# A change to a kernel

A Trainium2 kernel in raw Bass. Each change is traced through the code before it is run; then its result is given, and at the end why.

## The inputs

From the reference program:

~~~python
kernel_name = 'mk_gnn_preln_d1_gnn_r8_851e41'
_drawn_inputs = setup_inputs
def setup_inputs(seed: int=0):
    np.random.seed(seed)
    _w = jnp.asarray
    def _rec_inputs():
        import jax
        import jax.numpy as jnp
        _gk = jax.random.key(seed)
        x = -0.000202 + 1 * jax.random.normal(jax.random.fold_in(_gk, 1), (12500, 128), jnp.float32)
        src = jax.random.randint(jax.random.fold_in(_gk, 2), (200000,), 0, 12500, jnp.int32)
        dst = jnp.minimum((12500 * jax.random.uniform(jax.random.fold_in(_gk, 3), (200000,)) ** 2.0).astype(jnp.int32), 99999)
        _o = jnp.argsort(dst, stable=True)
        src = src[_o]
        dst = dst[_o]
        edge_attr_64 = 0.000155561 + 1.00019 * jax.random.normal(jax.random.fold_in(_gk, 11), (200000, 64), jnp.float32)
        return (x, src, dst, edge_attr_64)
    x, src, dst, edge_attr_64 = _rec_inputs()
    def _L0_gnn_setup():
        import jax, jax.numpy as jnp
        import numpy as np
        N_NODES, N_EDGES = (6250, 75000)
        NODE_DIM, EDGE_DIM = (128, 64)
        H, HD = (4, 32)
        key = jax.random.key(seed)
        k = jax.random.split(key, 6)
        node_features = jax.random.normal(k[0], (N_NODES, NODE_DIM), jnp.float32)
        edge_indices = jax.random.randint(k[1], (2, N_EDGES), 0, N_NODES, jnp.int32)
        edge_features = jax.random.normal(k[2], (N_EDGES, EDGE_DIM), jnp.float32)
        W_node = jax.random.normal(k[3], (H * HD, NODE_DIM), jnp.float32) / np.sqrt(NODE_DIM).astype(np.float32)
        W_edge = jax.random.normal(k[4], (H * HD, EDGE_DIM), jnp.float32) / np.sqrt(EDGE_DIM).astype(np.float32)
        a = jax.random.normal(k[5], (H, 3 * HD), jnp.float32)
        return {'node_features': node_features, 'edge_indices': edge_indices, 'edge_features': edge_features, 'W_node': W_node, 'W_edge': W_edge, 'a': a}
    _L0_gnn_all = _L0_gnn_setup()
    _L0_gnn_in = {k: v for k, v in _L0_gnn_all.items() if k in ('W_node', 'W_edge', 'a')}
    del _L0_gnn_all
    return {'x': x, 'src': src, 'dst': dst, 'edge_attr_64': edge_attr_64, 'L0_gnn_W_node': _L0_gnn_in['W_node'], 'L0_gnn_W_edge': _L0_gnn_in['W_edge'], 'L0_gnn_a': _L0_gnn_in['a']}
def setup_inputs(seed=0):
    import zlib
    import numpy as np
    out = dict(_drawn_inputs(seed))
    spreads = {}
    factors = {}
    for name, (base, spread) in spreads.items():
        noise = np.random.default_rng([zlib.crc32(name.encode()), seed]).standard_normal(out[name].shape)
        drawn = base * np.exp(spread * noise) if base else spread * noise
        out[name] = jnp.asarray(drawn.astype(out[name].dtype))
    for name, factor in factors.items():
        out[name] = (out[name] * factor).astype(out[name].dtype)
    return out
~~~

## The kernel

This version passes the check below. Parts that the changes do not touch are left out, as marked.

~~~python
import concourse.bass as bass
from concourse import mybir
from contextlib import ExitStack
N_NODES, N_EDGES, NODE_DIM, EDGE_DIM = 12500, 200000, 128, 64
HEADS, HD = 4, 32
P = 128
N_BLOCKS = -(-N_NODES // P)
N_TILES = -(-N_EDGES // P)
TB = -(-(N_TILES + N_BLOCKS - 1) // P)
NS = TB * P
G = 32
GS = G // 2
NG = NS // G
HG = HEADS * G
C = 32
# ... lines 16 to 18 left out
LAST = GS - (NS - (N_TILES + N_BLOCKS - 1))
CG = P // G
ROW = NODE_DIM + HEADS
HC = HD + 2
ACC = HEADS * HC + 1
SPAN = 3
TROW = P + 2
RING = 32
# ... lines 27 to 31 left out
XBUF = 4
DEEP = 4
HALF = 6
PAD_DST = 127 << 8
# ... lines 36 to 38 left out
def gat_kernel(nc, x, src, tiles, tile_ends, ea, w_node, w_edge, a, out):
    f32, bf16, i32, u8 = mybir.dt.float32, mybir.dt.bfloat16, mybir.dt.int32, mybir.dt.uint8
    ALU = mybir.AluOpType
    ACT = mybir.ActivationFunctionType
    X = mybir.AxisListType.X
# ... lines 44 to 49 stand in the diff
        def sb(name, shape, dt):
            return ctx.enter_context(nc.sbuf_tensor(name, shape, dt))
# ... lines 52 to 55 left out
        acc = sb("acc", [P, (N_BLOCKS + SPAN) * ACC], f32)
        acc_b = acc[:, :].rearrange("p (b c) -> p b c", c=ACC)
# ... lines 58 to 66 stand in the diff
        sel = sb("sel", [P, NCH, 2 * P], bf16)
        sel_f = sb("sel_f", [P, 2, P], f32)
        edge_t = sb("edge_t", [P, 2, HEADS, P], f32)
        src_i = sb("src_i", [P, N_TILES], i32)
        rel_s = sb("rel_s", [P, NS], bf16)
        last_s = sb("last_s", [P, NS], bf16)
        block_1h = sb("block_1h", [P, NS], bf16)
        first_ind = sb("first_ind", [P, NG], f32)
# ... lines 75 to 78 left out
        ident_b = sb("ident_b", [P, P], bf16)
        iota = sb("iota", [P, 2 * P], f32)
        pcol = sb("pcol", [P, 1], f32)
# ... lines 82 to 85 left out
        tgt_t = sb("tgt_t", [P, 3 * HEADS, P], bf16)
        tgt_slot = sb("tgt_slot", [P, 3 * HEADS, G], bf16)
        te, zs, z, arg_t, arg, enm, m = (sb(n, [P, HG], f32) for n in ("te", "zs", "z", "arg_t", "arg", "enm", "m"))
        keys, keys_t = (sb(n, [P, C], bf16) for n in ("keys", "keys_t"))
        first_eq, last_eq = (sb(n, [P, C], f32) for n in ("first_eq", "last_eq"))
        same = sb("same", [P, HG + 1], f32)
        rmax, rm1, mx, from_first, from_last = (sb(n, [P, HG], f32) for n in ("rmax", "rm1", "mx", "from_first", "from_last"))
        ends = sb("ends", [P, 2, C], f32)
        ends_t, ends_back, cols = (sb(n, [P, 2 * C], f32) for n in ("ends_t", "ends_back", "cols"))
        chunk_max, chunk_out = (sb(n, [HEADS, 2 * (P + 1)], f32) for n in ("chunk_max", "chunk_out"))
        fcont, mfwd, mbase = (sb(n, [HEADS, P + 1], f32) for n in ("fcont", "mfwd", "mbase"))
        drop = sb("drop", [HEADS, 1], f32)
        drop_diag = sb("drop_diag", [HEADS, HEADS], f32)
        alpha = sb("alpha", [P, HEADS], f32)
        bank = [pb(f"bank{i}", [P, 512]) for i in range(6)]
        ps_oht = pb("ps_oht", [P, GS, P], bf16)
# ... lines 102 to 110 stand in the diff
        tgt = vals_flat[:, 0:N_BLOCKS * HEADS].rearrange("p (b h) -> p b h", h=HEADS)
        in_vals = N_BLOCKS * HEADS
# ... lines 113 to 125 left out
        with ExitStack() as stage:
            def ssem(name):
                return stage.enter_context(nc.semaphore(name))
# ... lines 129 to 131 left out
            WP = NODE_DIM + 2 * HEADS
# ... lines 133 to 141 left out
            node_names = "bn mv std rstd rstd_ps shift hn_pool hn_dve hn_act hn_t_ps hn_t h_ps rows tgt".split()
            n_ = {n: ssem("node_" + n) for n in node_names}
            s_x, s_rows = [ssem(f"x_loaded{q}") for q in range(XBUF)], [ssem(f"rows_stored{q}") for q in range(2)]
# ... lines 145 to 147 left out
            def home(t, first, words):
# ... lines 149 to 155 stand in the diff
            ends_i = home(acc, in_acc, 3 * TB).bitcast(i32).rearrange("p (e c) -> p e c", e=3)
# ... lines 157 to 167 left out
            tile_bytes = tile_words.bitcast(u8).rearrange("p (c x b) -> p c x b", c=TB, b=4)
# ... lines 169 to 175 stand in the diff
            ones_b, less_b = ssb("ones_b", [P, P], bf16), ssb("less_b", [P, P], bf16)
            t13 = ssb("t13", [P, 12, TB], f32)
            span, real, cnt, tot, before, end, slot_block, block, same_block, unit, low, tile_lag = (t13[:, i, :] for i in range(12))
            carry = ssb("carry", [P, TB + 1], f32)
# ... lines 180 to 182 left out
            flag_rows = edge_t[0:2 * TB, 0, :, :].rearrange("r h e -> r (h e)").rearrange("r (s x) -> r s x", x=4)
            b5 = bank[5]
            ps_cols = b5[:, 2 * P:2 * P + NC * TB]
            ps_rstd = ps_oht[:, :, :].rearrange("p s c -> p (s c)").bitcast(f32)[:, 512:512 + DEEP * W].rearrange("p (q w) -> p q w", w=W)
            ps_pair = ps_oht[:, :, :].rearrange("p s c -> p (s c)").bitcast(f32)
            turn_bank = [ps_pair[:, 0:512], ps_pair[:, 512:1024]]
            s_w, s_a, s_amat0, s_wt_ps, s_wp = ssem("weights_loaded"), ssem("a_loaded"), ssem("a_zeroed"), ssem("weights_projected"), ssem("weights_copied")
            s_ends, s_id, s_id0, s_iota, s_set = ssem("ends_loaded"), ssem("ident_made"), ssem("ident_zeroed"), ssem("iota_made"), ssem("tables_set")
            s_dve, s_cnt, s_pre, s_sel, s_cols = ssem("dve_step"), ssem("counts_made"), ssem("prefix_made"), ssem("sel_made"), ssem("slot_columns")
            s_tiles, s_parts, s_last, s_diag, s_bps, s_bout = ssem("tiles_loaded"), ssem("tile_bytes_cast"), ssem("last_made"), ssem("blocks_on_diagonal"), ssem("blocks_spread"), ssem("blocks_out")
            s_slots, s_slots_out, s_brow = ssem("slots_made"), ssem("slots_out"), ssem("block_row_made")
# ... lines 194 to 205 stand in the diff
                @block_.sync
                def _(sp):
# ... lines 208 to 228 left out
                    for t in range(2):
# ... lines 230 to 238 stand in the diff
                        pool.wait_ge(n_["rstd"], g + 1)
                        if g >= 2:
                            pool.wait_ge(n_["hn_t_ps"], g - 1)
                        for w in range(ON_DVE + ON_ACT, W):
                            last = pool.tensor_scalar(hn[g % 2][:, w, :], xg[g % XBUF][:, w, :], mv[:, g % DEEP, w, 0:1], rstd[:, g % DEEP, w:w + 1],
                                                      ALU.subtract, ALU.mult)
                        last.then_inc(n_["hn_pool"], 1)
                    pool.iota(i_iota, pattern=[[1, 2 * P]], base=0, channel_multiplier=0).then_inc(s_iota, 1)
# ... lines 247 to 433 left out
                def _(act):
# ... lines 435 to 438 left out
                    def normalise(g):
# ... lines 440 to 442 left out
                        for w in range(ON_DVE, ON_DVE + ON_ACT):
                            last = S.activation(hn[g % 2][:, w, :], xg[g % XBUF][:, w, :], ACT.Relu, bias=shift[:, g % DEEP, w:w + 1],
# ... lines 445 to 461 left out
                    def weights():
                        act.wait_ge(s_wt_ps, 1)
                        act.wait_ge(s_set, 1)
                        S.copy(w_proj[:, :], bank[4][:, 0:WP])
                        for c in range(4):
                            for half in range(2):
                                r, col = slice(half * EDGE_DIM, (half + 1) * EDGE_DIM), 2 * HEADS * c + half * HEADS
                                last = S.copy(w_eatt[r, c, col:col + HEADS], bank[4][r, 2 * P:2 * P + HEADS])
                        last.then_inc(s_wp, 1)
                    def bytes_of(lo, hi, first):
# ... lines 472 to 478 stand in the diff
                        if kind == "flags":
                            S.copy(flag_rows[:, :, :].rearrange("r s x -> r x s"), v3(turn_bank[j % 2][0:2 * TB, :], P)).then_inc(s_slots_out, 1)
                        else:
                            c0, c1 = QUADS[n]
                            S.copy(SLOT_HOME[kind][:, c0 * P:c1 * P], turn_bank[j % 2][:, 0:(c1 - c0) * P]).then_inc(s_slots_out, 1)
                    def block_row_out(n):
                        c0, c1 = QUADS[n]
# ... lines 486 to 527 left out
                def _(pe):
# ... lines 529 to 549 left out
                    def spread(n):
                        c0, c1 = QUADS[n]
# ... lines 552 to 563 left out
                    def slots_of(j):
                        kind, n = JOBS[j]
                        if j >= 2:
                            pe.wait_ge(s_slots_out, j - 1)
                        if kind == "flags":
                            pe.wait_ge(s_flags, 1)
                            for x4 in range(4):
                                last = T.transpose(turn_bank[j % 2][0:2 * TB, x4 * P:(x4 + 1) * P], chunk_flags[:, :, :, x4].rearrange("p e c -> p (e c)"),
# ... lines 572 to 574 left out
                        if kind == "last":
                            pe.wait_ge(s_last, 1)
                            parts = [last_tile]
# ... lines 578 to 581 left out
                        c0, c1 = QUADS[n]
# ... lines 583 to 592 stand in the diff
                    pe.wait_ge(s_w, 48)
                    pe.wait_ge(s_a, 16 * HEADS)
                    T.transpose(bank[4][:, 0:P], wn, ident[:, :])
                    T.matmul(bank[4][:, P:P + 2 * HEADS], wn, a_mat[:, 0:2 * HEADS], start=True, stop=True)
                    T.matmul(bank[4][:, 2 * P:2 * P + HEADS], we2.rearrange("p a d -> p (a d)"),
                             a_mat[:, 2 * HEADS:], start=True, stop=True).then_inc(s_wt_ps, 1)
                    pe.wait_ge(s_cnt, 1)
                    T.matmul(b5[:, 0:TB], tri, cnt_b[:, :], start=True, stop=True)
# ... lines 601 to 607 left out
                    for k in range(TB):
# ... lines 609 to 611 left out
                        last = T.matmul(col, sel[:, k, 0:P], tile_cols[:, 0, k, :], start=(k == 0), stop=True)
# ... lines 613 to 636 left out
        E_BANK, SLOT_BANK, WORK_BANK = bank[0], bank[1], bank[5]
        SUM_BANK = bank[2:5]
        ps_te, ps_drop = E_BANK[:, 0:3 * HG], E_BANK[:, 3 * HG:3 * HG + HEADS]
        ps_edge = SLOT_BANK[0:G, :]
        ps_turned = SLOT_BANK[:, :].rearrange("p (h s) -> p h s", h=HEADS)
        ps_tgt_slot = SLOT_BANK[:, 0:3 * HEADS * G]
        ps_iota, ps_ex, ps_att, ps_fmax = (WORK_BANK[:, n * P:(n + 1) * P] for n in range(4))
        with ExitStack() as stage:
            def ssem(name):
# ... lines 646 to 655 stand in the diff
                    self.n = n
                    self.use, self.r = n // 2, n % 2
                    self.first = n == 0
                def __add__(self, d):
                    return Group(self.n + d)
            BATCHES = [list(range(t, min(t + SPAN, GS))) for t in range(0, GS, SPAN)]
            NB = len(BATCHES)
            PAIRED = GS // SPAN * SPAN
            s_place = ssem("places_made")
            def weighted(g, a):
                return vals_end if g.n + 1 == NG and a == 0 else vals
            def done_batches(g, a, b):
                return (2 * g.n + a) * NB + b + 1
# ... lines 669 to 676 left out
            def iterations(eng, start, body, finish):
                start(Group(0))
                for n in range(NG):
                    body(Group(n), n > 0, n + 1 < NG, n + 2 < NG)
                finish(Group(NG - 1))
            with nc.Block() as block:
                @block.sync
                def _(sp):
                    def copies(h, batches=range(GS // BATCH)):
# ... lines 686 to 689 left out
                        for b in batches:
# ... lines 691 to 696 left out
                            _, places = nc.values_load_multi_w_load_instructions(
                                place_row[:, n * BATCH:(n + 1) * BATCH], engines=[mybir.EngineType.SP], min_val=0, max_val=RING - 1,
                                skip_runtime_bounds_check_because="the front masks the places with the ring's length less one")
                            if n:
                                sp.wait_ge(s["copied"], 16 * BATCH * n)
                            for q, landed in enumerate(ready):
# ... lines 703 to 708 stand in the diff
                        sp.dma_start(flag_row[:, g.r, :, 0:P], flags.rearrange("e g x -> g e x")[ds(g.n, 1), :, :].broadcast_to((HEADS, 2, P))).then_inc(s_fl[g.r], 16)
                    def load_edges(t):
                        sp.wait_ge(s["edge_ps"], t - 1 if t <= AHEAD else t)
                        sp.dma_start(eattr_of(t).rearrange("p c n -> p (c n)"), ea[t * P:(t + 1) * P, :]).then_inc(eattr_loaded(t)[0], 16)
                    def store_edges(t):
                        sp.wait_ge(s["edge_out"], t + 1)
                        rows = edge_rows[t * G:(t + 1) * G, :].rearrange("(i j) (h e) -> (j h) i e", j=8, h=HEADS)
                        sp.dma_start(rows, edge_out[:, t % 2, :].rearrange("p (i e) -> p i e", e=P)).then_inc(s_er[t % 2], 16)
                    def load_edge_rows(c):
# ... lines 718 to 720 left out
                        if c:
                            sp.wait_ge(s["edge_turned"], c)
# ... lines 723 to 728 stand in the diff
                            if t + 2 <= AHEAD:
                                load_edges(t + 2)
                            store_edges(t)
# ... lines 732 to 737 stand in the diff
                            load_flags(g + 1)
# ... lines 739 to 742 left out
                            load_edges(t + 1)
# ... lines 744 to 749 stand in the diff
                            n = COPY_AT.index(g.n)
                            sp.dma_start(out_g[n, :, :], x_out[n, :, :]).then_inc(s_copied, 16)
                        if g.n == NG - 3:
                            sp.wait_ge(s["edge_ps"], NTG)
                            sp.dma_start(x_again[ADDED], x_out[ADDED, :, :]).then_inc(s_again[ADDED], 16)
                    def finish(g):
                        sp.wait_ge(s["vals"], 2 * g.n)
# ... lines 757 to 763 stand in the diff
                def _(pool):
                    for k in range(FRONT // BLK, NB_TILES):
                        if k >= RING // BLK:
                            i = k - RING // BLK
                            if i % 8 == 0:
                                _, reuse = nc.values_load_multi_w_load_instructions(
                                    reuse_row[:, i + 1:i + 9], engines=[mybir.EngineType.Pool], min_val=16 * BATCH, max_val=16 * NS)
# ... lines 771 to 775 left out
                def _(pe):
                    T = nc.tensor
                    places = {}
                    def slot_targets(g):
# ... lines 780 to 786 left out
                        for c in range(3 * HEADS):
                            last = T.matmul(ps_tgt_slot[:, c * G:(c + 1) * G], tgt_t[0:N_BLOCKS, c, :],
                                            block_1h[0:N_BLOCKS, ds(g.n * G, G)], start=True, stop=True)
                        last.then_inc(s["tgt_slot_ps"], 1)
                    def edge_scores(t, targets_copied, turned_copied):
# ... lines 792 to 798 left out
                        for c in range(4):
                            last = T.matmul(ps_edge, w_eatt[:, c, :], eattr_of(t)[:, c, :], start=(c == 0), stop=(c == 3))
                        last.then_inc(s["edge_ps"], 1)
                    def turn_edges(c, targets_copied):
                        pe.wait_ge(s["tgt_slot"], targets_copied)
                        pe.wait_ge(s["edge_out"], min(CG * c + AHEAD, NTG) if c else AHEAD - 2)
                        pe.wait_ge(s_et, 16 * (c + 1))
                        pe.wait_ge(s["sel_cast"], c + 1)
                        for h in range(HEADS):
# ... lines 808 to 820 stand in the diff
                            pe.wait_ge(s["tgt_slot"], g.n + 1)
                            if not g.first:
                                pe.wait_ge(s["te"], g.n)
                            if g.n >= 2:
# ... lines 825 to 834 stand in the diff
                    def sums(g, a, batches):
                        if 0 in batches:
                            if g.first and a == 0:
                                pe.wait_ge(s_place, 2)
# ... lines 839 to 846 stand in the diff
                            if wide:
# ... lines 848 to 854 stand in the diff
                            last = T.transpose(ps_oht[0:N_BLOCKS, c, :], tgt_parts[:, c // HEADS, :, c % HEADS], ident_b[:, :])
                        last.then_inc(s["tgt_ps"], 1)
                        for t in range(2):
                            edge_scores(t, 0, 0)
# ... lines 859 to 867 stand in the diff
                            edge_scores(t, 1, 1)
                        slot_targets(g + 1)
# ... lines 870 to 877 stand in the diff
                            target_parts(g + 1, 0)
# ... lines 879 to 886 stand in the diff
                        if second:
                            slot_targets(g + 2)
                        if nxt and (g.n + 1) % CG == 0:
                            turn_edges((g.n + 1) // CG, min(g.n + 3, NG))
                        sums(g, 0, range(3, NB))
                    iterations(pe, start, body, lambda g: sums(g, 1, range(LAST // 3)))
                @block.scalar
                def _(act):
                    S = nc.scalar
# ... lines 896 to 900 left out
                    def targets_out(g):
                        act.wait_ge(s["tgt_slot_ps"], g.n + 1)
                        S.copy(tgt_slot[:, :, :].rearrange("p c s -> p (c s)"), ps_tgt_slot).then_inc(s["tgt_slot"], 1)
                    def cast_sel(c):
                        if c:
                            act.wait_ge(s["edge_turned"], c)
                            S.copy(sel_f[:, 0, :], sel[:, c - 1, P:2 * P])
                        S.copy(sel_f[:, 1, :], sel[:, c, 0:P]).then_inc(s["sel_cast"], 1)
                    def turned_out(c):
                        act.wait_ge(s["edge_turned"], c + 1)
# ... lines 911 to 927 stand in the diff
                        act.wait_ge(s["m"], g.n + 1)
                        if not g.first:
                            act.wait_ge(s["vals"], 2 * g.n)
                        S.activation(enm[:, :], m[:, :], ACT.Exp, scale=-1.0).then_inc(s["enm"], 1)
                    def rescale_factor(g):
                        act.wait_ge(s["drop_ps"], g.n + 1)
                        if not g.first:
                            act.wait_ge(s["scaled"], g.n)
                        S.activation(alpha[:, :], ps_drop, ACT.Exp, scale=first_ind[:, ds(g.n, 1)]).then_inc(s["alpha"], 1)
                    def start(g):
                        cast_sel(0)
                        for t in range(2):
                            edge_scores_out(t)
# ... lines 941 to 974 stand in the diff
                    def by_head(t, inner):
                        return t.rearrange("p (h e) -> p h e", e=inner)
                    def slots(g):
                        return ds(g.n * G, G)
# ... lines 979 to 987 stand in the diff
                        V.transpose(keys_t[:, :], keys[:, :]).then_inc(s["keys_t"], 1)
                        dve.wait_ge(s["keys_t"], g.n + 1)
                        V.tensor_tensor(by_head(same[:, 0:P], C)[:, :, 1:C], keys_t[:, 1:C].unsqueeze(1).broadcast_to((P, HEADS, C - 1)),
                                        keys_t[:, 0:C - 1].unsqueeze(1).broadcast_to((P, HEADS, C - 1)), ALU.is_equal).then_inc(s["same"], 1)
# ... lines 992 to 998 stand in the diff
                        dve.wait_ge(s["copied"], (g.n + 1) * (16 * G))
                        pair = (halves[:, 0:2, :, :], halves[:, 2::-2, :, :], halves[:, 1:3, :, :])[g.n % 3]
                        V.tensor_tensor(zs[:, :].rearrange("p (h a s) -> p h a s", h=HEADS, a=2), pair[:, :, :, NODE_DIM:ROW].rearrange("p a s h -> p h a s"),
                                        te[:, :].rearrange("p (h a s) -> p h a s", h=HEADS, a=2), ALU.add).then_inc(s["zs"], 1)
                        dve.wait_ge(s["zs"], g.n + 1)
                        dve.wait_ge(s["edge_t"], g.n // CG + 1)
                        V.tensor_tensor(z[:, :].rearrange("p (h s) -> p h s", h=HEADS), zs[:, :].rearrange("p (h s) -> p h s", h=HEADS),
                                        edge_t[:, g.n // CG % 2, :, g.n % CG * G:(g.n % CG + 1) * G], ALU.add).then_inc(s["z"], 1)
                        dve.wait_ge(s["z"], g.n + 1)
                        V.scalar_tensor_tensor(out=zs[:, :], in0=z[:, :], scalar=0.2, in1=z[:, :], op0=ALU.mult, op1=ALU.max).then_inc(s["lrelu"], 1)
# ... lines 1009 to 1013 left out
                        V.tensor_tensor_scan(ps_fmax, same[:, 0:P], ps_att, 0.0, ALU.mult, ALU.max).then_inc(s["fwd"], 1)
                        dve.wait_ge(s["fwd"], g.n + 1)
                        V.tensor_tensor_scan(rmax[:, ::-1], same[:, P:0:-1], ps_fmax[:, ::-1], 0.0, ALU.mult, ALU.max).then_inc(s["rmax"], 1)
                    def chunk_ends(g):
                        dve.wait_ge(s["rmax"], g.n + 1)
                        V.tensor_copy(ends[:, :, 0:HEADS], by_head(rmax[:, :], C)[:, :, 0:C:C - 1].rearrange("p h e -> p e h")).then_inc(s["ends"], 1)
# ... lines 1020 to 1041 left out
                        V.tensor_tensor(drop[:, :], chunk_max[:, P:P + 1], chunk_out[:, P:P + 1], ALU.subtract).then_inc(s["drop"], 1)
# ... lines 1043 to 1053 left out
                        V.tensor_scalar(drop_diag[:, :], ident[0:HEADS, 0:HEADS], drop[:, 0:1], None, ALU.mult).then_inc(s["drop_diag"], 1)
                        V.tensor_copy(chunk_max[:, P:P + 1], chunk_out[:, 2 * P:2 * P + 1]).then_inc(s["carry"], 1)
# ... lines 1056 to 1087 left out
                        V.tensor_copy(vh[:, :, :, HD], ex).then_inc(s["vals_ex"], 1)
# ... lines 1089 to 1105 left out
                        V.tensor_tensor(a_h, a_h, alpha[:, :].unsqueeze(2).broadcast_to((P, HEADS, HC)), ALU.mult).then_inc(s["scaled"], 1)
                    def adds(g, a, count=GS):
# ... lines 1108 to 1110 left out
                        for b, slots_of in enumerate(BATCHES):
# ... lines 1112 to 1115 left out
                            else:
                                dve.wait_ge(s["added"], done_batches(g, a, b - 1))
                            dve.wait_ge(s["sum_ps"], done_batches(g, a, b))
                            wide = SPAN if len(slots_of) > 1 else 1
                            a_blk = block_acc(blocks[slots_of[0]], wide)
                            V.tensor_tensor(a_blk, a_blk, SUM_BANK[b % 3][:, 0:wide * ACC], ALU.add).then_inc(s["added"], 1)
                    def start(g):
                        dve.wait_ge(s["tgt_ps"], 1)
                        V.tensor_copy(tgt_t[0:N_BLOCKS, :, :], ps_oht[0:N_BLOCKS, 0:3 * HEADS, :]).then_inc(s["tgt_t"], 1)
# ... lines 1125 to 1135 stand in the diff
                        chunk_ends(g)
                        chunk_chain(g)
                        chunk_back(g)
                        drop_and_carry(g)
                        maxima(g)
                        if not nxt:
# ... lines 1142 to 1159 stand in the diff
                return stage.enter_context(nc.semaphore(name))
            def ssb(name, shape, dt):
                return stage.enter_context(nc.sbuf_tensor(name, shape, dt))
            y_flat = oh_flat[:, G * P // 2:G * P // 2 + FLAT]
            den, inv = (vals_flat[:, n * 512:n * 512 + N_BLOCKS * HEADS] for n in range(2))
            den3, inv3 = (t.rearrange("p (b h) -> p b h", h=HEADS) for t in (den, inv))
            s_e, s_d, s_r, s_m, s_y, s_out = (ssem(n) for n in ("empty_nodes", "denominators", "reciprocals", "normalised", "results", "stored"))
# ... lines 1167 to 1169 left out
            with nc.Block() as block:
# ... lines 1171 to 1189 left out
                def _(act):
                    act.wait_ge(s_r, 1)
                    for b in LAST_PART:
                        for h in range(HEADS):
                            last = nc.scalar.activation(a_all[:, b, h, 0:HD], a_all[:, b, h, 0:HD], ACT.Copy, scale=den3[:, b, h:h + 1])
# ... lines 1195 to 1242 left out
    ends = np.full((3, NS), PAD_DST, np.int32)
# ... lines 1244 to 1246 left out
    ends = np.ascontiguousarray(ends.reshape(3, TB, P).transpose(2, 0, 1))
# ... lines 1248 to 1260 left out
~~~

## The check

Each version is built for the chip and then run in the instruction-level simulator with its race detector on. The run must end, and the outputs must be finite and agree with the reference within bounds. A version can fail by a data race, a semaphore race, a deadlock, NaN or inf, wrong values, a read of memory that it has not written, or a refusal by the build. The simulator fills memory that was never written with NaN and refuses most reads of bytes that still belong to an earlier tile.

## Change 1, to the kernel above

~~~diff
--- before.py
+++ after.py
@@ -44,6 +44,7 @@
     ds = bass.ds
     table = nc.dram_tensor("node_table", [N_BLOCKS * P, ROW], f32, kind="Internal").ap()
     edge_rows = nc.dram_tensor("edge_scores", [NTG * G, HEADS * P], f32, kind="Internal").ap()
+    slot_keys = nc.dram_tensor("slot_keys", [NS, P], bf16, kind="Internal").ap()
     flags = nc.dram_tensor("chunk_flags", [2, NG, P], f32, kind="Internal").ap()
     ctx = ExitStack()
     with ctx:
@@ -58,9 +59,8 @@
         gath = sb("gath", [P, RING + 3 * GS, ROW], f32)
         ring, halves = gath[:, 0:RING, :], gath[:, RING:, :].rearrange("p (h j) r -> p h j r", h=3)
         vals = sb("vals", [P, GS, ACC], f32)
-        onehot_b = sb("onehot_b", [P, 2, G, P], bf16)
-        onehot = sb("onehot", [P, 3, 3, P], f32)
-        onehot_t = sb("onehot_t", [P, GS, P], bf16)
+        onehot = sb("onehot", [P, 2, GS, P], f32)
+        onehot_t = sb("onehot_t", [P, 2, GS, P], bf16)
         eattr = sb("eattr", [P, 4, 4 * P], f32)
         edge_out = sb("edge_out", [G, 2, 4 * P], f32)
         edge_s = sb("edge_s", [P, 2, HEADS, P], f32)
@@ -102,9 +102,8 @@
         def v3(t, cols):
             return t.rearrange("p (a c) -> p a c", c=cols)
         gath_flat = gath[:, :, :].rearrange("p s r -> p (s r)")
-        oh_flat = onehot_b[:, :, :, :].rearrange("p a s r -> p (a s r)").bitcast(f32)
+        oh_flat = onehot[:, :, :, :].rearrange("p a s r -> p (a s r)")
         ea_flat = eattr[:, :, :].rearrange("p s r -> p (s r)")
-        of_flat = onehot[:, :, :, :].rearrange("p a s r -> p (a s r)")
         vals_flat = vals[:, :, :].rearrange("p s c -> p (s c)")
         third = RING * ROW + 2 * GS * ROW
         eattr_b = gath_flat[:, third:third + 16 * P].rearrange("p (c e) -> p c e", c=4)
@@ -149,7 +148,7 @@
                 return t[:, first:first + words]
             def tile_form(t, first):
                 return home(t, first, NS // 2).bitcast(bf16).rearrange("p (c x) -> p c x", c=TB)
-            ot_flat = onehot_t[:, :, :].rearrange("p s c -> p (s c)").bitcast(f32)
+            ot_flat = onehot_t[:, :, :, :].rearrange("p a s c -> p (a s c)").bitcast(f32)
             in_gath, in_oh = (XBUF + 4) * WD, 2 * W * WP + 2 * N_BLOCKS * HEADS
             NC = 12
             in_acc = TB * TROW + 2 * P + 1
@@ -169,7 +168,8 @@
             val_diag = tile_form(vals_flat, in_vals)
             ends_rhs, ones_f = home(vals_flat, in_vals + NS // 2, NS // BLK), home(vals_flat, in_vals + NS // 2 + NS // BLK, P)
             dst_lo, dst_hi = tile_form(gath_flat, in_gath), tile_form(oh_flat, in_oh)
-            last_tile, diag = tile_form(of_flat, 0), tile_form(ot_flat, 0)
+            last_tile, diag = tile_form(ot_flat, NS // 2), tile_form(ot_flat, 0)
+            key_rows = tile_form(gath_flat, RING * ROW)
             tri = home(gath_flat, in_gath + NS // 2, P // 2).bitcast(bf16)
             step1 = home(gath_flat, in_gath + NS // 2 + P // 2, 2 * P)
             i_iota, i_pcol = (home(acc, TB * TROW + a, n).bitcast(i32) for a, n in ((0, 2 * P), (2 * P, 1)))
@@ -194,12 +194,14 @@
             s_first, s_flags, s_flags_out, s_fi = ssem("first_keys_spread"), ssem("flags_made"), ssem("flags_stored"), ssem("first_ind_made")
             s_split, s_eps, s_tcols = ssem("tgt_split"), ssem("eps_made"), ssem("tile_columns_made")
             s_src, s_lag, s_lag_ps, s_lag_row = ssem("src_loaded"), ssem("tile_lags_on_diagonal"), ssem("tile_lags_spread"), ssem("tile_lag_rows_out")
+            s_keys_out = ssem("slot_keys_stored")
             s_ones_f, s_ready = ssem("slot_ends_made"), ssem("batch_ends_offset")
             QUADS = [(c, min(c + 4, TB)) for c in range(0, TB, 4)]
             NQ = len(QUADS)
             SPREAD_AT = 3
             ON_DVE, ON_ACT = 3, 1
-            JOBS = [("last", 0), ("last", 1), ("flags", 0), ("rel", 0), ("last", 2), ("rel", 1), ("rel", 2), ("last", 3), ("rel", 3)]
+            JOBS = [("last", 0), ("last", 1), ("flags", 0), ("keys", 0), ("rel", 0), ("keys", 1), ("last", 2), ("rel", 1), ("keys", 2),
+                    ("rel", 2), ("keys", 3), ("last", 3), ("rel", 3)]
             LAG_BANK = bank[0:NQ]
             LAST_LAG = N_TILES - 1 - (TB - 1) * P
             with nc.Block() as block_:
@@ -230,9 +232,13 @@
                         sp.dma_start(eattr_of(t).rearrange("p c n -> p (c n)"), ea[t * P:(t + 1) * P, :]).then_inc(s_ea[t], 16)
                     sp.wait_ge(s_slots_out, JOBS.index(("flags", 0)) + 1)
                     sp.dma_start(flags.rearrange("e (c q) n -> (e c) (q n)", q=CG), flag_rows[:, :, :].rearrange("r s x -> r (s x)")).then_inc(s_flags_out, 16)
+                    for n, (c0, c1) in enumerate(QUADS):
+                        sp.wait_ge(s_slots_out, JOBS.index(("keys", n)) + 1)
+                        sp.dma_start(slot_keys.rearrange("(c s) e -> s c e", s=P)[:, c0:c1, :], key_rows[:, c0:c1, :]).then_inc(s_keys_out, 16)
                     for q in range(2):
                         sp.wait_ge(s_rows[q], 16 * (N_NODE_GROUPS // 2))
                     sp.wait_ge(s_flags_out, 16)
+                    sp.wait_ge(s_keys_out, 16 * NQ)
                 @block_.gpsimd
                 def _(pool):
                     def normalise(g):
@@ -472,7 +478,7 @@
                         act.wait_ge(s_tiles, 16)
                         S.copy(lo, tile_bytes[:, :, first:first + P, 0]).then_inc(s_parts, 1)
                         S.mul(hi, tile_bytes[:, :, first:first + P, 1], 256.0).then_inc(s_parts, 1)
-                    SLOT_HOME = {"last": last_s, "rel": rel_s}
+                    SLOT_HOME = {"last": last_s, "rel": rel_s, "keys": key_rows.rearrange("p c e -> p (c e)")}
                     def slots_out(j):
                         kind, n = JOBS[j]
                         act.wait_ge(s_slots, j + 1)
@@ -583,10 +589,11 @@
                         pe.wait_ge(s_sel, c1)
                         for c in range(c0, c1):
                             terms = [(t[:, k, :], sel[:, k, (c - k) * P:(c - k + 1) * P]) for t in parts for k in (c - 1, c) if k >= 0]
-                            if kind == "rel":
+                            if kind != "last":
                                 terms.append((less_b[:, :], diag[:, c, :]))
                             for i, (of_tile, of_slot) in enumerate(terms):
-                                last = T.matmul(turn_bank[j % 2][:, (c - c0) * P:(c - c0 + 1) * P], of_tile, of_slot, start=(i == 0), stop=(i == len(terms) - 1))
+                                pair = (of_slot, of_tile) if kind == "keys" else (of_tile, of_slot)
+                                last = T.matmul(turn_bank[j % 2][:, (c - c0) * P:(c - c0 + 1) * P], *pair, start=(i == 0), stop=(i == len(terms) - 1))
                         last.then_inc(s_slots, 1)
                     pe.wait_ge(s_id, 1)
                     turn(0)
@@ -646,10 +653,11 @@
                 return stage.enter_context(nc.semaphore(name))
             s_er = [ssem(f"edge_scores_stored{q}") for q in range(2)]
             s_et = ssem("edge_rows_loaded")
+            s_kt = [ssem(f"keys_spread{q}") for q in range(2)]
             s_fl = [ssem(f"flags_loaded{r}") for r in range(2)]
-            names = ("sel_cast tgt_ps tgt_t te zs edge_ps edge_out edge_turned edge_t onehot oht_ps oht tgt_slot_ps tgt_slot scores_ps iota z lrelu att fwd rmax ends ends_t ends_row "
+            names = ("sel_cast tgt_ps tgt_t te zs edge_ps edge_out edge_turned edge_t onehot oht tgt_slot_ps tgt_slot target_ps iota z lrelu att fwd rmax ends ends_t ends_row "
                      "fcont mfwd mbase mrun cfirst ends_back cols keys keys_t same first_eq last_eq from_first rm1 from_last mx m arg_t arg "
-                     "ex enm drop drop_diag drop_ps carry alpha scaled vals_h vals_ex vals cast sum_ps added copied").split()
+                     "ex enm drop drop_diag drop_ps carry alpha scaled vals_h vals_ex vals sum_ps added copied").split()
             s = {n: ssem(n) for n in names}
             class Group:
                 def __init__(self, n):
@@ -703,6 +711,11 @@
                                 sp.wait_ge(s_g[q], landed)
                             for j, place in enumerate(places):
                                 sp.dma_start(halves[:, h % 3, b * BATCH + j, :], ring[:, ds(place, 1), :].rearrange("p o r -> p (o r)")).then_inc(s["copied"], 16)
+                    def load_keys(h):
+                        if h >= 2:
+                            sp.wait_ge(s["target_ps"], h - 1)
+                        sp.dma_start(onehot_t[:, h % 2, :, :].rearrange("p s e -> p (s e)"),
+                                     slot_keys.rearrange("(h s) e -> h (s e)", s=GS)[ds(h, 1), :].broadcast_to((P, GS * P))).then_inc(s_kt[h % 2], 16)
                     def load_flags(g):
                         if g.n >= 2:
                             sp.wait_ge(s["cfirst"], g.n - 1)
@@ -723,6 +736,8 @@
                         n = min(P, NTG * G - c * P)
                         sp.dma_start(edge_s[0:n, c % 2, :, :].rearrange("p h e -> p (h e)"), edge_rows[c * P:c * P + n, :]).then_inc(s_et, 16)
                     def start(g):
+                        load_keys(0)
+                        load_keys(1)
                         for t in range(AHEAD):
                             if t < 4:
                                 copies(t // 2, [t % 2])
@@ -732,6 +747,8 @@
                             if t + 1 == CG:
                                 load_edge_rows(0)
                                 load_flags(g)
+                        load_keys(2)
+                        load_keys(3)
                         copies(2)
                     def body(g, prev, nxt, second):
                         if nxt:
@@ -744,6 +761,8 @@
                         if t < NTG:
                             store_edges(t)
                         for h in (2 * g.n + 3, 2 * g.n + 4):
+                            if h + 1 < 2 * NG:
+                                load_keys(h + 1)
                             if h < 2 * NG:
                                 copies(h)
                         if g.n in COPY_AT:
@@ -757,7 +776,7 @@
                         sp.wait_ge(s["copied"], 16 * NS)
                         for n in range(ADDED + 1, ADDED + 3):
                             sp.dma_start(x_again[n], x_out[n, :, :]).then_inc(s_again[n], 16)
-                        sp.wait_ge(s["cast"], 2 * NB * g.n)
+                        sp.wait_ge(s["sum_ps"], done_batches(g, 0, NB - 1))
                         sp.dma_start(x_again[ADDED + 3], x_out[ADDED + 3, :, :]).then_inc(s_again[ADDED + 3], 16)
                     iterations(sp, start, body, finish)
                 @block.gpsimd
@@ -808,13 +827,6 @@
                             for k in range(max(c - 1, 0), c + 1):
                                 last = T.matmul(ps_turned[:, h, :], edge_s[:, k % 2, h, :], sel_f[:, k - c + 1, :], start=(k == max(c - 1, 0)), stop=(k == c))
                         last.then_inc(s["edge_turned"], 1)
-                    def onehot_transposes(g, a):
-                        pe.wait_ge(s["onehot"], g.n * 2 + a + 1)
-                        if not (g.first and a == 0):
-                            pe.wait_ge(s["oht"], g.n * 2 + a)
-                        for j in range(GS):
-                            last = T.transpose(ps_oht[:, j, :], onehot_b[:, g.r, a * GS + j, :], ident_b[:, :])
-                        last.then_inc(s["oht_ps"], 1)
                     def target_parts(g, a):
                         pe.wait_ge(s["oht"], g.n * 2 + a + 1)
                         if a == 0:
@@ -825,10 +837,9 @@
                                 pe.wait_ge(s["alpha"], g.n - 1)
                         for j in range(GS):
                             slot = a * GS + j
-                            last = T.matmul(ps_te[:, 3 * HEADS * slot:3 * HEADS * (slot + 1)], onehot_t[:, j, :], tgt_slot[:, :, slot],
+                            last = T.matmul(ps_te[:, 3 * HEADS * slot:3 * HEADS * (slot + 1)], onehot_t[:, a, j, :], tgt_slot[:, :, slot],
                                             start=True, stop=True)
-                        if a == 1:
-                            last.then_inc(s["scores_ps"], 1)
+                        last.then_inc(s["target_ps"], 1)
                     def spread_drop(g):
                         pe.wait_ge(s["drop_diag"], g.n + 1)
                         T.matmul(ps_drop, ones[:, :], drop_diag[:, :], start=True, stop=True).then_inc(s["drop_ps"], 1)
@@ -839,8 +850,8 @@
                             places[g.n, a] = row_values(g, a, mybir.EngineType.PE, (SPAN - 1) * ACC)
                         for b in batches:
                             if b == 0:
+                                pe.wait_ge(s["onehot"], g.n * 2 + a + 1)
                                 pe.wait_ge(s["vals"], g.n * 2 + a + 1)
-                            pe.wait_ge(s["cast"], g.n * (2 * NB) + (a * NB + b + 1))
                             if not (g.first and a == 0 and b < 3):
                                 pe.wait_ge(s["added"], done_batches(g, a, b - 3))
                             into, wide = SUM_BANK[b % 3], len(BATCHES[b]) > 1
@@ -848,7 +859,7 @@
                                 T.matmul(into[:, 0:SPAN * ACC], zero_b[:, :], block_1h[:, 0:SPAN * ACC], start=True, stop=False)
                             for j in BATCHES[b]:
                                 at = into[:, ds(places[g.n, a][j], ACC)] if j % SPAN else into[:, 0:ACC]
-                                last = T.matmul(at, onehot[:, b % 3, j % 3, :], weighted(g, a)[:, j, :], start=not wide, stop=j == BATCHES[b][-1])
+                                last = T.matmul(at, onehot[:, a, j, :], weighted(g, a)[:, j, :], start=not wide, stop=j == BATCHES[b][-1])
                             last.then_inc(s["sum_ps"], 1)
                     def start(g):
                         for c in range(3 * HEADS):
@@ -859,9 +870,7 @@
                         slot_targets(g)
                         for t in range(2, AHEAD - 2):
                             edge_scores(t, 1, 0)
-                        onehot_transposes(g, 0)
                         target_parts(g, 0)
-                        onehot_transposes(g, 1)
                         target_parts(g, 1)
                         turn_edges(0, 1)
                         for t in range(AHEAD - 2, AHEAD):
@@ -870,8 +879,6 @@
                     def body(g, prev, nxt, second):
                         if prev:
                             sums(g + -1, 1, range(3))
-                        if nxt:
-                            onehot_transposes(g + 1, 0)
                         if g.n + AHEAD < NTG:
                             edge_scores(g.n + AHEAD, g.n + 2, g.n // CG + 1)
                         if nxt:
@@ -879,8 +886,6 @@
                         if prev:
                             sums(g + -1, 1, range(3, NB))
                         spread_drop(g)
-                        if nxt:
-                            onehot_transposes(g + 1, 1)
                         sums(g, 0, range(3))
                         if nxt:
                             target_parts(g + 1, 1)
@@ -911,17 +916,6 @@
                         if c >= 2:
                             act.wait_ge(s["z"], CG * (c - 1))
                         S.copy(edge_t[:, c % 2, :, :], ps_turned).then_inc(s["edge_t"], 1)
-                    def onehot_out(g, a):
-                        act.wait_ge(s["oht_ps"], g.n * 2 + a + 1)
-                        S.copy(onehot_t[:, :, :], ps_oht[:, :, :]).then_inc(s["oht"], 1)
-                    def casts(g, a, batches):
-                        if 0 in batches:
-                            act.wait_ge(s["onehot"], g.n * 2 + a + 1)
-                        for b in batches:
-                            if not (g.first and a == 0 and b < 3):
-                                act.wait_ge(s["sum_ps"], g.n * (2 * NB) + (a * NB + b - 2))
-                            j, w = BATCHES[b][0], len(BATCHES[b])
-                            S.copy(onehot[:, b % 3, 0:w, :], onehot_b[:, g.r, a * GS + j:a * GS + j + w, :]).then_inc(s["cast"], 1)
                     def exponentials(g):
                         act.wait_ge(s["arg"], g.n + 1)
                         S.activation(ps_ex, arg[:, :], ACT.Exp).then_inc(s["ex"], 1)
@@ -941,34 +935,22 @@
                         targets_out(g)
                         for t in range(2, AHEAD - 2):
                             edge_scores_out(t)
-                        onehot_out(g, 0)
-                        onehot_out(g, 1)
                         turned_out(0)
                         for t in range(AHEAD - 2, AHEAD):
                             edge_scores_out(t)
                         targets_out(g + 1)
                     def body(g, prev, nxt, second):
-                        if prev:
-                            casts(g + -1, 1, range(3))
-                        if nxt:
-                            onehot_out(g + 1, 0)
                         if g.n + AHEAD < NTG:
                             edge_scores_out(g.n + AHEAD)
-                        if prev:
-                            casts(g + -1, 1, range(3, NB))
                         exponentials(g)
-                        casts(g, 0, range(3))
                         rescale_factor(g)
                         if nxt and (g.n + 2) % CG == 0 and (g.n + 2) // CG < NCH:
                             cast_sel((g.n + 2) // CG)
-                        if nxt:
-                            onehot_out(g + 1, 1)
                         if second:
                             targets_out(g + 2)
                         if nxt and (g.n + 1) % CG == 0:
                             turned_out((g.n + 1) // CG)
-                        casts(g, 0, range(3, NB))
-                    iterations(act, start, body, lambda g: casts(g, 1, range(LAST // 3)))
+                    iterations(act, start, body, lambda g: None)
                 @block.vector
                 def _(dve):
                     V = nc.vector
@@ -979,9 +961,12 @@
                     def make_onehot(g, a):
                         if g.first and a == 0:
                             dve.wait_ge(s["iota"], 1)
-                        V.tensor_tensor(onehot_b[:, g.r, a * GS:(a + 1) * GS, :], ps_iota.unsqueeze(1).broadcast_to((P, GS, P)),
+                        V.tensor_tensor(onehot[:, a, :, :], ps_iota.unsqueeze(1).broadcast_to((P, GS, P)),
                                         rel_s[:, ds(g.n * G + a * GS, GS)].unsqueeze(2).broadcast_to((P, GS, P)),
                                         ALU.is_equal).then_inc(s["onehot"], 1)
+                    def turned_onehot(g, a):
+                        dve.wait_ge(s_kt[a], 16 * (g.n + 1))
+                        V.tensor_scalar(onehot_t[:, a, :, :], onehot_t[:, a, :, :], pcol[:, 0:1], None, ALU.is_equal).then_inc(s["oht"], 1)
                     def key_flags(g):
                         V.tensor_copy(keys[:, :], rel_s[:, slots(g)]).then_inc(s["keys"], 1)
                         dve.wait_ge(s["keys"], g.n + 1)
@@ -992,7 +977,7 @@
                         V.tensor_tensor(first_eq[:, :], keys_t[:, :], keys_t[:, 0:1].broadcast_to((P, C)), ALU.is_equal).then_inc(s["first_eq"], 1)
                         V.tensor_tensor(last_eq[:, :], keys_t[:, :], keys_t[:, C - 1:C].broadcast_to((P, C)), ALU.is_equal).then_inc(s["last_eq"], 1)
                     def scores(g):
-                        dve.wait_ge(s["scores_ps"], g.n + 1)
+                        dve.wait_ge(s["target_ps"], 2 * g.n + 2)
                         V.tensor_reduce(te[:, :].rearrange("p (h s) -> p h s", h=HEADS), ps_te.rearrange("p (s q h) -> p h s q", q=3, h=HEADS),
                                         X, ALU.add).then_inc(s["te"], 1)
                         dve.wait_ge(s["te"], g.n + 1)
@@ -1125,11 +1110,12 @@
                         dve.wait_ge(s["tgt_t"], 1)
                         V.memset(vals[:, :, ACC - 1], 1.0)
                         V.tensor_copy(ps_iota, iota[:, 0:P]).then_inc(s["iota"], 1)
+                        turned_onehot(g, 0)
+                        turned_onehot(g, 1)
                         make_onehot(g, 0)
-                        make_onehot(g, 1)
-                        make_onehot(g + 1, 0)
                         window_places()
                         key_flags(g)
+                        turned_onehot(g + 1, 0)
                     def body(g, prev, nxt, second):
                         scores(g)
                         run_maxima(g)
@@ -1142,18 +1128,21 @@
                             V.memset(vals_end[:, :, ACC - 1], 1.0)
                             weighted_rows(g, 0)
                             adds(g + -1, 1)
+                            make_onehot(g, 1)
                             weighted_rows(g, 1, LAST)
                             adds(g, 0)
                             return
                         if prev:
                             adds(g + -1, 1)
                         weighted_rows(g, 0)
-                        make_onehot(g + 1, 1)
+                        turned_onehot(g + 1, 1)
+                        make_onehot(g, 1)
                         key_flags(g + 1)
                         adds(g, 0)
                         if second:
-                            make_onehot(g + 2, 0)
+                            turned_onehot(g + 2, 0)
                         weighted_rows(g, 1)
+                        make_onehot(g + 1, 0)
                     iterations(dve, start, body, lambda g: adds(g, 1, LAST))
         with ExitStack() as stage:
             def ssem(name):
~~~

### Trace

**1. The hunks in order.**
- DRAM `slot_keys` [1664,128] bf16 is new.
- `onehot_b` goes. `onehot` becomes f32 [P,2,16,128] and `onehot_t` becomes bf16 [P,2,16,128].
- `oh_flat` now views `onehot`, `of_flat` goes, and `ot_flat` grows.
- `last_tile` moves to `ot_flat` at NS//2. `key_rows` is placed in `gath_flat` at RING*ROW.
- The front gains `s_keys_out`, four "keys" jobs, SP stores with a final wait, a `SLOT_HOME` entry, and swapped matmul operands.
- In the main stage `s_kt[2]` and `target_ps` arrive; `oht_ps`, `scores_ps` and `cast` go.
- SP gains `load_keys`, and its last wait changes.
- PE loses `onehot_transposes` and the `cast` waits. ACT loses `onehot_out` and `casts`.
- DVE gains `turned_onehot`, and `make_onehot` is moved.

**2. Sizes.** N_BLOCKS=98, N_TILES=1563, TB=13, NS=1664, NG=52, LAST=12, NB=6, NQ=4. The three old tensors take 16384+4608+4096=25088 B per partition. The new ones take 16384+8192=24576 B, so space shrinks. `ot_flat` has 2048 words: `diag` holds 0..831 and `last_tile` 832..1663. `oh_flat` stays at 4096 words.

**3. Does the swapped matmul give the transpose?** "rel" forms out[edge,slot] as the sum over k of of_tile[k,edge]*of_slot[k,slot]. With `pair = (of_slot, of_tile)` the result is out[slot,edge] with the same terms, including `less_b` with `diag`. The copy to bf16 rounds as it does for `rel_s`, so the keys have equal values. Quad 3 has one chunk, 128 columns, and both sides agree on that. The `parts` line for "keys" is left out.

**4. DRAM round trip.** The row is c*128+s on the store, and h*16+s on the load. Four DMAs add 64 to `s_keys_out`, and SP waits `16 * NQ` before the block ends, so every later `load_keys` reads landed data. The store waits `JOBS.index(("keys", n)) + 1`, and ACT increments in job order.

**5. Is `key_rows` free while it is written?** It covers words 4224..5055 of `gath_flat`. The node pipeline's tiles lie somewhere below `in_gath = (XBUF + 4) * WD`. Their homes and the trips at which jobs run are left out. Jobs on `turn_bank[1]` share a bank with `ps_rstd`, which suggests they run late. This stays open and carries no finding.

**6. Ring of `onehot_t`.** `load_keys(h)` waits `target_ps` >= h-1.
- h=2 needs `target_parts(0,0)`, count 1.
- h=53 needs count 52, which is (25,1), the last reader of half 1.
- h=103 needs 102, which is (50,1).

`s_kt[a]` is waited at 16*(g+1), and the next load on that semaphore cannot be issued before the PE has consumed the previous half. One DMA per semaphore is in flight.

**7. `turned_onehot`.** The input and output are the same bf16 SBUF bytes, with exact overlap. The scalar `pcol` is an f32 [P,1] from the front. The result [node,slot,edge] is the required lhsT. PE waits `oht` >= 2g+a+1, and the DVE calls come in the order (0,0),(0,1),(1,0),(1,1),(2,0), so the counts match.

**8. Can SP, PE and DVE wait in a ring?** In body g, SP issues keys 2g+4, copies 2g+3, keys 2g+5, copies 2g+4. Keys 2g+4 need `target_parts(g+1,0)`. That needs `te` of g and `oht` 2g+3, made in DVE body g-1. Keys 2g+5 need `target_parts(g+1,1)`, hence `turned_onehot(g+1,1)`, whose keys 2g+3 were issued in SP body g-1. For g=0, keys 2 and 3 come from `start`, after edge stores that need no DVE step beyond `tgt_t`. At g=49, keys 102 and 103 are the last issued, and DVE uses them in bodies 49 and 50. No cycle shows.

**9. Overwriting `onehot`.** `make_onehot(g,1)` follows `adds(g-1,1)`, whose waits on `sum_ps` cover all batches of the old half 1. `make_onehot(g+1,0)` follows `adds(g,0)`. PE waits `onehot` 2g+a+1 and `vals`. In the last body, half 1 is remade after `adds(50,1)`. Half 0 was made in body 50.

**10. SP's finish.** The wait is now 102*6+6=618 on `sum_ps`, the end of the sums of (51,0). After that, half 0 of `onehot` has no reader. This agrees with a destination in the first half of `oh_flat`, though its definition is left out.

**11. Bank 5.** `make_onehot` reads `ps_iota` there, while ACT writes `ps_ex` there. Both moved calls stand after `weighted_rows(g,0)`, which consumes `ex`, and before the next `arg`. The accesses remain ordered.

**12. Waits that went with the removed ACT blocks: is bank 0 still ordered?** `ps_te` is columns 0..383 of `E_BANK` and `ps_drop` is columns 384..387, so they share one bank. PE body g runs `spread_drop(g)`, `sums(g, 0, range(3))`, `target_parts(g + 1, 1)`. ACT reads `ps_drop` in `rescale_factor(g)`, which increments `alpha` to g+1.

Formerly `target_parts(g+1,1)` waited for `oht` 2g+4, an increment by ACT's `onehot_out(g + 1, 1)`. That stood after `rescale_factor(g)` on ACT's FIFO queue, so the read preceded the write.

Now `oht` 2g+4 comes from DVE's `turned_onehot(g + 1, 1)`. The explicit `alpha` wait has value g.n-1 with argument g+1, which is only g, and it was met before `spread_drop(g)`.

**13. Does another path supply `alpha` g+1?** At g=1, `sums(1,0,0..2)` waits `onehot` 3, `vals` 3 and `added` up to 12. All are met by DVE after `adds(0,1)` and `weighted_rows(1,0)`. Those wait on ACT directly only through `ex` and `enm`, which precede `rescale_factor`.

DVE needs `alpha` for the "scaled" multiply. That multiply must follow `adds(g-1,1)`. In the last body `weighted_rows(g,0)` stands before those adds, so the multiply belongs with `adds(g,0)`. That is after `turned_onehot(g+1,1)`. Its exact call line is left out.

So the ACT read of bank 0 and the PE write of bank 0 in `target_parts(g+1,1)` have no ordering chain. The Trainium skill's PSUM page counts any two engines on one bank and quadrant as a collision, even at disjoint columns. In time, `weighted_rows(g,0)` is long and the ACT read is short, so actual overlap is unlikely. A detector that goes by order would still see the pair.

**14. The other banks.** `SLOT_BANK` keeps its `tgt_slot` and `edge_out` arguments. `SUM_BANK` keeps its `added` waits. `tgt_slot` is overwritten only after `slot_targets(g+2)`, which follows `target_parts(g+1,1)` in PE order.

**15. Weighing.** Values, counts, space and progress all hold. The fault found is the lost ordering in bank 0 between `rescale_factor(g)` and `target_parts(g+1,1)`, first met in body 0. Whether it is reported depends on the detector judging banks by order and not by time. `key_rows` over the node tiles is a second, unseen chance of the same kind. The forecast is a data race in bank 0, with a pass almost as likely.

Verdict before the run: it fails with a data race (chance of passing: 46 in 100).

### Result

The version failed with a data race.

~~~text
PsumBankConflict: PSUM bank conflict (core 0): PE WRITE(bank0) and the earlier Activation READ(bank0) both use PSUM bank 0, partitions 0-31, and nothing orders them: the earlier instruction is Activation instruction #152 and engine PE is only synchronized with Activation instructions through #151.
Prior Instruction I-46989 : ACT Activation wait:S[drop_ps]>=1 out=[dt.float32@alpha_set:[[4, 128], [1, 4]]] in=[dt.float32@bank0_set+384:[[512, 128], [1, 4]], 0, dt.float32@first_ind_set:[[52, 128], [1, 1]], 0] func=ActivationFunctionType.Exp  update:S[alpha]++1
Current Instruction I-33136 :  PE Matmult wait:S[oht]>=4 out=[dt.float32@bank0_set+192:[[512, 128], [1, 12]]] in=[dt.bfloat16@tgt_slot_set+16:[[384, 128], [32, 12]], dt.bfloat16@onehot_t_set+2048:[[4096, 128], [1, 128]]] start_tensor_calc=True stop_tensor_calc=True tile_size=(128, 128) tile_position=(0, 0) 
~~~

## Trying a fix

Steps 12 and 13 found it. The message names body 0: PE's `wait:S[oht]>=4` write at `bank0_set+192` is slot 16 of `target_parts(g + 1, 1)`; Activation #152 reads `ps_drop` at `bank0_set+384` and updates `alpha`. PE must wait for that update.

~~~diff
--- before.py
+++ after.py
@@ -836,4 +836,6 @@
                             if g.n >= 2:
                                 pe.wait_ge(s["alpha"], g.n - 1)
+                        elif g.n:
+                            pe.wait_ge(s["alpha"], g.n)
                         for j in range(GS):
                             slot = a * GS + j
~~~

For `target_parts(g + 1, 1)` the new count is g+1, the update of `rescale_factor(g)`, so the bank 0 read ends first. It needs `spread_drop(g)`, issued earlier on PE, and `scaled` g, likely from the preceding DVE body, so no ring shows. It also covers `edge_scores_out` before it on ACT. Unseen homes of front tiles under the early `load_keys`, and left-out waits, remain the risk; a pass is likely. Chance of passing: 85 in 100.

The patched version passed the check.

The run confirms that `elif g.n:` with `pe.wait_ge(s["alpha"], g.n)` orders the pair and makes no deadlock in the simulator; the patched version was not run on a chip. It cures the fault without more order than bank 0 needs. It gives up the overlap of `rescale_factor(g)` with `target_parts(g + 1, 1)`, which the kernel before the change did not have either. The forecast's place for `scaled` g was a guess at left-out lines.

## Why change 1 failed

The Trainium skill's PSUM page gives the rule: two engines must not access one bank and quadrant at once, disjoint columns included. Before the change the PE's `oht` wait carried that order through ACT's queue; the remaining `alpha` wait sits under `if a == 0:` and never served the second half.

On a chip, overlap would raise `PSUM_COLLISION` and could spoil the read. Nothing guarantees that they stay apart, but whether they ever overlap was not run, and `weighted_rows(g, 0)` between them makes it unlikely.

The trace in hindsight. The forecast of a failure was right, by the true cause, and steps 12 and 13 decided it.

One clause is false for the reported trip. Step 12 says the explicit `alpha` wait "was met before `spread_drop(g)`"; in body 0 the argument is Group(1), `if g.n >= 2` is false, and no `alpha` wait exists. From body 1 on, its value g is as stated.

A clause of step 8 is false too: it says that the edge stores before keys 2 and 3 in `start` "need no DVE step beyond `tgt_t`". ACT runs `turned_out(0)` before the last two `edge_scores_out` calls of `start`, and `turned_out(0)` waits for `turn_edges(0, 1)`, which PE issues after `target_parts(g, 1)`. So the last two stores need both `turned_onehot` calls of group 0. Those calls need only keys 0 and 1, which SP issues first, so no ring follows.

Step 13 placed the "scaled" multiply by inference from left-out lines; the message confirms the missing order for body 0 only. Its "actual overlap is unlikely" is a timing guess. Step 5's doubt about `key_rows` also rested on left-out homes. The patched version keeps those lines and passes, which settles it for the simulator only.

To carry over. When a semaphore's increment moves to another engine, list what the old engine had finished before that increment, above all accesses to a PSUM bank that the waiting engine uses next, and check that each one that conflicts with the waiting engine's next work is still ordered by another path.
